# A change to a kernel

A Trainium2 kernel in raw Bass. Each change is traced through the code before it is run; then its result is given, and at the end why.

## The inputs

From the reference program:

~~~python
kernel_name = 'mk_early_fusion_d4_tok_img768_r4_f5456f'
~~~

The reference program's inputs, by name, type and shape:

~~~text
x: float32 [16, 1, 256, 256]
txt: float32 [16, 128, 192]
L0_tok_w: float32 [192, 1024]
L0_tok_b: float32 [192]
L0_attn_Wq: float32 [192, 192]
L0_attn_Wk: float32 [192, 192]
L0_attn_Wv: float32 [192, 192]
L0_ffn_router_w: float32 [8, 192]
L0_ffn_Wg: float32 [8, 768, 192]
L0_ffn_Wu: float32 [8, 768, 192]
L0_ffn_Wd: float32 [8, 192, 768]
L1_attn_Wqkv: float32 [576, 192]
L1_attn_Wproj: float32 [192, 192]
L1_attn_bproj: float32 [192]
L1_attn_s_q: float32 []
L1_attn_s_k: float32 []
L1_attn_s_v: float32 []
L1_attn_s_attn: float32 []
L1_attn_s_after: float32 []
L1_ffn_Wr: float32 [16, 192]
L1_ffn_W1: float32 [16, 192, 768]
L1_ffn_b1: float32 [16, 768]
L1_ffn_W2: float32 [16, 768, 192]
L1_ffn_b2: float32 [16, 192]
L2_attn_W_qkv: float32 [192, 576]
L2_attn_W_proj: float32 [192, 192]
L2_attn_b_proj: float32 [192]
L2_attn_gamma: float32 [192]
L2_attn_beta: float32 [192]
L2_attn_random_features: float32 [64, 16]
L2_ffn_weights_in: float32 [21, 192]
L2_ffn_weights_out: float32 [21, 192]
L3_attn_w_qkv: float32 [576, 192]
L3_attn_w_proj: float32 [192, 192]
L3_attn_b_proj: float32 [192]
L3_ffn_phi: float32 [64, 16, 192]
L3_ffn_ln_g: float32 [64, 192]
L3_ffn_ln_b: float32 [64, 192]
L3_ffn_w1: float32 [64, 192, 384]
L3_ffn_b1: float32 [64, 384]
L3_ffn_w2: float32 [64, 384, 192]
L3_ffn_b2: float32 [64, 192]
~~~

## The kernel

This version passes the check below. Parts that the changes do not touch are left out, as marked.

~~~python
from contextlib import ExitStack
import numpy as np
import concourse.bass as bass
from concourse import mybir
F32 = mybir.dt.float32
BF16 = mybir.dt.bfloat16
I32 = mybir.dt.int32
U32 = mybir.dt.uint32
ALU = mybir.AluOpType
ACT = mybir.ActivationFunctionType
AXX = mybir.AxisListType.X
B, N, D = 16, 192, 192
H2 = 96
TILES = 2 * B
T = B * N
LANES = 2
TURNS = B // LANES
HEADS, DH = 12, 16
GROUPS = 3
ROUND = 12582912.0
EPS = 1e-5
def ds(start, size):
    return bass.ds(start, size)
class Core:
    def __init__(self, nc, ctx):
        self.nc, self.ctx, self.sems = nc, ctx, []
# ... lines 27 to 30 left out
        self.ident = self.sb("ident", [128, 128])
    def sb(self, name, shape, dt=F32, ctx=None):
        return (ctx or self.ctx).enter_context(self.nc.sbuf_tensor(name, shape, dt))
    def ps(self, name, shape, ctx, dt=F32):
        return ctx.enter_context(self.nc.psum_tensor(name, shape, dt))
# ... lines 36 to 44 left out
def halves(w):
    return w.rearrange("(a p) n -> p a n", p=H2)
def embed(k, patchesT, tok_wT, tok_b, txt, visits):
    nc, h = k.nc, k.h
    PF, PT = 1024, 64
    FC = PF // 128
# ... lines 51 to 53 left out
        bias = k.sb("tok_bias", [1, D], ctx=ctx)
        zeros = k.sb("tok_zeros", [128, 8 * D], ctx=ctx)
# ... lines 56 to 59 left out
        turns = B // 2 // LANES
# ... lines 61 to 116 left out
        both, apart, squares, spread, within, var, std, warm = (
            k.sb(f"{name}_{x}", [H2, TILES], ctx=ctx) for x in ("both", "apart", "squares", "spread", "within", "var", "std", "warm"))
# ... lines 119 to 148 left out
        at = ds(b * 2 + t, 1)
        last = k.nc.vector.tensor_scalar(out[:, t:t + 1, :], k.h[:, at, :], k.mean[:, at], k.rstd[:, at],
                                         ALU.subtract, ALU.mult)
    return last
def turn(pe, k, out, rows):
    for dh in range(2):
        for th in range(2):
            last = pe.transpose(out[:, dh * N + th * H2:dh * N + th * H2 + H2],
                                rows[:, th, dh * H2:dh * H2 + H2], k.ident[0:H2, 0:H2])
    return last
def split2(x):
    return x.rearrange("p (a n) -> p a n", a=2)
# ... lines 161 to 163 left out
        wq, wk, wv = (k.sb(f"a0_w{x}", [H2, 2, D], ctx=ctx) for x in "qkv")
        def lanes(name, shape, dt=F32):
            return [k.sb(f"a0_{name}{u}", shape, dt, ctx=ctx) for u in range(LANES)]
        rows, xT, qT, kT, v = (lanes(x, [H2, 2, D]) for x in ("rows", "xT", "qT", "kT", "v"))
        prob, probT = (lanes(x, [H2, 2, N]) for x in ("prob", "probT"))
        nmax, psum_, den, rden = (lanes(x, [H2, 2]) for x in ("nmax", "psum", "den", "rden"))
        bank = [[k.ps(f"a0_bank{u}{j}", [128, 512], ctx) for j in range(4)] for u in range(LANES)]
        S = {x: k.sem(f"a0_{x}") for x in (
            "w_in", "rows", "turned", "xT", "qkv", "qT", "kT", "v", "scores", "nmax", "prob", "probs_turned",
            "probT", "out", "den", "rden", "added")}
# ... lines 174 to 247 left out
                    nc.vector.tensor_copy(probT[u][:], view(u, 1)).then_inc(S["probT"], 1)
# ... lines 249 to 260 left out
FC = FF // 128
# ... lines 262 to 268 left out
        rows = [k.sb(f"{name}_rows{u}", [H2, 2, D], ctx=ctx) for u in range(LANES)]
        xT = [k.sb(f"{name}_xT{u}", [H2, 2, D], ctx=ctx) for u in range(LANES)]
        pT = [k.ps(f"{name}_pT{u}", [128, 512], ctx) for u in range(LANES)]
        pL = [k.ps(f"{name}_pL{u}", [128, 512], ctx) for u in range(LANES)]
        w_in, rowed, turned, copied, kept, scored, logged = (
            k.sem(f"{name}_{x}") for x in ("w_in", "rowed", "turned", "copied", "kept", "scored", "logged"))
# ... lines 275 to 334 left out
        gap, e, den, rden = (small(x) for x in ("gap", "e", "den", "rden"))
# ... lines 336 to 341 left out
        before = k.ps(f"{name}_before", [128, 512], ctx)
        total = k.ps(f"{name}_total", [128, 512], ctx)
        step, counted, to_exp, exped, masked, summed = (
            k.sem(f"{name}_{x}") for x in ("step", "counted", "to_exp", "exped", "masked", "summed"))
# ... lines 346 to 450 left out
        rows = [k.sb(f"{name}_g{u}", [H2, 2, E], ctx=ctx) for u in range(LANES)]
# ... lines 452 to 454 left out
        w_in, rowed, turned, copied, summed = (k.sem(f"{name}_g{x}") for x in ("w_in", "rowed", "turned", "copied", "summed"))
# ... lines 456 to 501 left out
def experts(k, name, visits, answers, expert_of, E, w_in1, w_in2, w_down, b1):
# ... lines 503 to 506 left out
    with ExitStack() as ctx:
        def two(x, shape):
            return [k.sb(f"{name}_{x}{r}", shape, ctx=ctx) for r in range(2)]
        w1, wd = two("w1_", [H2, 2, FF]), two("wd_", [128, FC, D])
        w2 = two("w2_", [H2, 2, FF]) if gated else None
        bias = None if gated else two("b1_", [128, FC])
        rows, xT = two("vrows", [128, RC, D]), two("vxT", [H2, 2, ROWS])
# ... lines 514 to 518 left out
        loaded = [k.sem(f"{name}_loaded{r}") for r in range(2)]
        rowed = [k.sem(f"{name}_vrowed{r}") for r in range(2)]
        stored = [k.sem(f"{name}_vstored{r}") for r in range(2)]
        turned, copied, lifted, gates, hidden, lowered, outed = (
            k.sem(f"{name}_v{x}") for x in ("turned", "copied", "lifted", "gates", "hidden", "lowered", "outed"))
# ... lines 524 to 570 left out
        def _(act):
            with act.Fori(0, NT // 2) as i:
# ... lines 573 to 575 left out
                for r in range(2):
                    n = i * 2 + r
                    for j in range(FC):
# ... lines 579 to 582 left out
                        else:
                            nc.scalar.activation(hid[r][:, j, :], pg[j % 3][:, 0:ROWS], ACT.Gelu,
                                                 bias=bias[r][:, j:j + 1]).then_inc(hidden, 1)
# ... lines 586 to 608 left out
def collect(k, name, answers, wts, place_of, parts=4):
    nc, h = k.nc, k.h
    with ExitStack() as ctx:
        got = [k.sb(f"{name}_got{r}", [H2, TILES, D], ctx=ctx) for r in range(2)]
        come = [k.sem(f"{name}_come{p}") for p in range(parts)]
        scaled, added = k.sem(f"{name}_scaled"), k.sem(f"{name}_added")
# ... lines 615 to 624 left out
        def _(dve):
            for p in range(parts):
                at = slice(p * n, p * n + n)
# ... lines 628 to 653 left out
PAD = GROUPS * 128
ROUNDS = 4
HR = HEADS // ROUNDS
def head_rows(x, hd):
    j = hd % 4
    return x[32 * j:32 * j + 32, hd // 4, :]
def project_padded(pe, bank, v_bank, xT, wqk, wv):
    for g in range(GROUPS):
        for which in range(2):
            c = which * PAD + g * 128
            for d in range(2):
                pe.matmul(bank[:, g, which * N:which * N + N], wqk[:, d, c:c + 128], xT[:, d, :],
                          start=(d == 0), stop=(d == 1))
    for t in range(2):
        for d in range(2):
            last = pe.matmul(v_bank[0:H2, t * D:t * D + D], xT[:, d, t * H2:t * H2 + H2], wv[:, d, :],
                             start=(d == 0), stop=(d == 1))
    return last
def times_turned(pe, out, turned_rows, w):
    for t in range(2):
        for d in range(2):
            last = pe.matmul(out[:, t, :], turned_rows[:, d, t * H2:t * H2 + H2], w[:, d, :],
                             start=(d == 0), stop=(d == 1))
    return last
def attention1(k, wqk_src, wv_src, wproj_src, bias_src, steps_src):
    nc, h = k.nc, k.h
    LO, HI, TOP = -4.0, 3.0, 7.0
    with ExitStack() as ctx:
        wqk = k.sb("a1_wqk", [H2, 2, 2 * PAD], ctx=ctx)
        wv = k.sb("a1_wv", [H2, 2, D], ctx=ctx)
        wp = k.sb("a1_wp", [H2, 2, D], ctx=ctx)
        bias = k.sb("a1_bias", [H2, D], ctx=ctx)
# ... lines 686 to 690 left out
        rows, xT = lanes("rows", [H2, 2, D]), lanes("xT", [H2, 2, D])
        qk_s, qk_c = lanes("qk_s", [128, 2 * GROUPS, N]), lanes("qk_c", [128, 2 * GROUPS, N])
        qk = lanes("qk", [128, 2 * GROUPS, N], BF16)
# ... lines 694 to 696 left out
        at = lanes("at", [H2, HR, 2 * N], BF16)
        o_s, o_c, o = lanes("o_s", [H2, 2, D]), lanes("o_c", [H2, 2, D]), lanes("o", [H2, 2, D])
        oT = lanes("oT", [H2, 2, D])
        bank = [k.ps(f"a1_bank{u}", [128, 4, 512], ctx) for u in range(LANES)]
        S = {x: k.sem(f"a1_{x}") for x in (
            "loaded", "consts", "biased", "rows", "turned", "xT", "qkv", "scaled", "clipped", "qkv_ready", "scores",
            "at_scaled", "at_clipped", "at_ready", "out", "o_scaled", "o_clipped", "o_ready", "o_turned",
            "oT", "projected")}
        block = ctx.enter_context(nc.Block())
        def both(u, j):
# ... lines 707 to 715 left out
        def _(pool):
            pool.wait_ge(S["loaded"], 80)
            with pool.Fori(0, TURNS) as i:
                for u in range(LANES):
                    pool.wait_ge(S["rows"], i * LANES + u + 1)
                    hb = h[:, ds((i * LANES + u) * 2, 2), :]
# ... lines 722 to 724 left out
        def _(pe):
            pe.wait_ge(S["loaded"], 80)
            with pe.Fori(0, TURNS) as i:
                for u in range(LANES):
                    pe.wait_ge(S["rows"], i * LANES + u + 1)
                    turn(pe, k, bank[u][0:H2, 3, :], rows[u]).then_inc(S["turned"], 1)
                for u in range(LANES):
                    pe.wait_ge(S["xT"], i * LANES + u + 1)
                    project_padded(pe, bank[u], bank[u][:, 3, :], xT[u], wqk, wv).then_inc(S["qkv"], 1)
                for r in range(ROUNDS):
                    for u in range(LANES):
                        if r == 0:
                            pe.wait_ge(S["qkv_ready"], i * LANES + u + 1)
                        for n in range(HR):
                            hd = r * HR + n
                            q, kk = (head_rows(qk[u][:, w * GROUPS:(w + 1) * GROUPS, :], hd) for w in range(2))
# ... lines 741 to 743 left out
                        last.then_inc(S["scores"], 1)
# ... lines 745 to 755 left out
                for u in range(LANES):
                    pe.wait_ge(S["o_ready"], i * LANES + u + 1)
                    turn(pe, k, bank[u][0:H2, 0, :], o[u]).then_inc(S["o_turned"], 1)
                for u in range(LANES):
                    pe.wait_ge(S["oT"], i * LANES + u + 1)
                    times_turned(pe, both(u, 1), oT[u], wp).then_inc(S["projected"], 1)
        @block.scalar
        def _(act):
            act.wait_ge(S["consts"], 2)
            with act.Fori(0, TURNS) as i:
                for u in range(LANES):
                    act.wait_ge(S["turned"], i * LANES + u + 1)
                    nc.scalar.activation(xT[u][:], both(u, 3), ACT.Copy).then_inc(S["xT"], 1)
                for u in range(LANES):
                    act.wait_ge(S["qkv"], i * LANES + u + 1)
# ... lines 771 to 773 left out
                    nc.scalar.activation(v_s[u][:], both(u, 3), ACT.Identity, scale=inv[0:H2, 2:3]).then_inc(S["scaled"], 1)
                for r in range(ROUNDS):
                    for u in range(LANES):
                        act.wait_ge(S["scores"], (i * ROUNDS + r) * LANES + u + 1)
                        nc.scalar.activation(at_s[u][:], bank[u][0:H2, 0:HR, 0:2 * N], ACT.Relu,
                                             scale=fac[0:H2, 1:2]).then_inc(S["at_scaled"], 1)
                for u in range(LANES):
                    act.wait_ge(S["out"], i * LANES + u + 1)
                    nc.scalar.activation(o_s[u][:], both(u, 3), ACT.Identity, scale=fac[0:H2, 3:4]).then_inc(S["o_scaled"], 1)
                for u in range(LANES):
                    act.wait_ge(S["o_turned"], i * LANES + u + 1)
                    nc.scalar.activation(oT[u][:], both(u, 0), ACT.Copy).then_inc(S["oT"], 1)
        @block.vector
        def _(dve):
# ... lines 788 to 790 left out
            nc.vector.reciprocal(inv[:], s[:]).then_inc(S["consts"], 1)
            nc.vector.tensor_scalar(fac[:, 0:1], s[:, 0:1], s[:, 1:2], DH ** -0.5 / N, ALU.mult, ALU.mult)
            nc.vector.tensor_scalar(fac[:, 2:3], s[:, 3:4], s[:, 2:3], None, ALU.mult).then_inc(S["clipped"], LANES)
# ... lines 794 to 796 left out
            nc.vector.tensor_scalar(fac[:, 3:4], fac[:, 2:3], inv[:, 4:5], None, ALU.mult).then_inc(S["consts"], 1)
            with dve.Fori(0, TURNS) as i:
# ... lines 799 to 804 left out
                for u in range(LANES):
                    dve.wait_ge(S["clipped"], LANES + i * LANES + u + 1)
                    rounded(qk[u][:], qk_c[u][:])
                    rounded(v[u][:], v_c[u][:]).then_inc(S["qkv_ready"], 1)
                for r in range(ROUNDS):
                    for u in range(LANES):
# ... lines 811 to 814 left out
                        nc.vector.tensor_scalar(at[u][:], at_c[u][:], ROUND, None, ALU.subtract).then_inc(S["at_ready"], 1)
                for u in range(LANES):
                    dve.wait_ge(S["o_scaled"], i * LANES + u + 1)
                    nc.vector.tensor_scalar(o_c[u][:], o_s[u][:], LO, HI, ALU.max, ALU.min).then_inc(S["o_clipped"], 1)
                for u in range(LANES):
                    dve.wait_ge(S["o_clipped"], i * LANES + u + 1)
                    rounded(o[u][:], o_c[u][:]).then_inc(S["o_ready"], 1)
                for u in range(LANES):
                    dve.wait_ge(S["projected"], i * LANES + u + 1)
                    dve.wait_ge(S["biased"], i * LANES + u + 1)
                    hb = h[:, ds((i * LANES + u) * 2, 2), :]
# ... lines 826 to 936 stand in the diff
                        for t in range(2):
                            last = pe.matmul(s_bank[:, g, t * H2:t * H2 + H2],
                                             low[:, t, 4 * g:4 * g + 4, :].rearrange("p h e -> p (h e)"),
# ... lines 940 to 957 stand in the diff
            project(0)
            all_steps(pe, step)
        @block.scalar
        def _(act):
# ... lines 962 to 1020 stand in the diff
PAIRS = HEADS // 2
def attention2(k, wqkv_src, feat_src, wproj_src, bias_src):
    nc, cent = k.nc, k.cent
    EPS_N = 1e-6 * FEATURES
    with ExitStack() as ctx:
        w = k.sb("a2_w", [H2, 2, 3 * D], ctx=ctx)
        wp = k.sb("a2_wp", [H2, 2, D], ctx=ctx)
        bias = k.sb("a2_bias", [H2, D], ctx=ctx)
# ... lines 1029 to 1032 left out
        rows, xT, qT, kT, q2, k2 = (lanes(x, [H2, 2, D]) for x in ("rows", "xT", "qT", "kT", "q2", "k2"))
        v = lanes("v", [H2, 2, HEADS, VA])
        qp = lanes("qp", [128, PAIRS, N])
        kp = lanes("kp", [H2, 2, HEADS * FEATURES])
        kv = lanes("kv", [128, PAIRS, 2 * VA])
        den, rden = lanes("den", [H2, 2, HEADS]), lanes("rden", [H2, 2, HEADS])
        o, oT, y = lanes("o", [H2, 2, D]), lanes("oT", [H2, 2, D]), lanes("y", [H2, 2, D])
        bank = [k.ps(f"a2_bank{u}", [128, 4, 512], ctx) for u in range(LANES)]
        S = {x: k.sem(f"a2_{x}") for x in (
            "loaded", "preset", "rows", "turned", "xT", "qkv", "copied", "q_feat", "qp", "k_feat", "kp", "kv_sums",
            "kv", "out", "den", "rden", "o", "o_turned", "oT", "projected", "y")}
        block = ctx.enter_context(nc.Block())
        def both(u, j):
            return split2(bank[u][0:H2, j, 0:2 * D])
        def sums(u):
            return bank[u][0:H2, 1, 0:2 * HEADS * VA].rearrange("p (t h e) -> p t h e", t=2, h=HEADS)
        @block.sync
        def _(sp):
            sp.dma_start(w[:], halves(wqkv_src)).then_inc(S["loaded"], 16)
            sp.dma_start(wp[:], halves(wproj_src)).then_inc(S["loaded"], 16)
            sp.dma_start(bias[:], bias_src.broadcast_to([H2, D])).then_inc(S["loaded"], 16)
# ... lines 1054 to 1056 left out
        def _(pool):
            for u in range(LANES):
                nc.gpsimd.memset(v[u][:], 1.0).then_inc(S["preset"], 1)
                nc.gpsimd.memset(kv[u][:], 0.0).then_inc(S["preset"], 1)
        @block.tensor
        def _(pe):
            pe.wait_ge(S["loaded"], 80)
            with pe.Fori(0, TURNS) as i:
                for u in range(LANES):
                    pe.wait_ge(S["rows"], i * LANES + u + 1)
                    turn(pe, k, bank[u][0:H2, 0, :], rows[u]).then_inc(S["turned"], 1)
                for u in range(LANES):
# ... lines 1069 to 1075 left out
                    times_turned(pe, both(u, 2), xT[u], w[:, :, 2 * D:3 * D]).then_inc(S["qkv"], 1)
# ... lines 1077 to 1109 left out
                for u in range(LANES):
                    pe.wait_ge(S["o"], i * LANES + u + 1)
                    turn(pe, k, bank[u][0:H2, 2, :], o[u]).then_inc(S["o_turned"], 1)
                for u in range(LANES):
                    pe.wait_ge(S["oT"], i * LANES + u + 1)
                    times_turned(pe, both(u, 3), oT[u], wp).then_inc(S["projected"], 1)
        @block.scalar
        def _(act):
            act.wait_ge(S["preset"], 2 * LANES)
            with act.Fori(0, TURNS) as i:
                for u in range(LANES):
                    act.wait_ge(S["turned"], i * LANES + u + 1)
                    nc.scalar.activation(xT[u][:], both(u, 0), ACT.Copy).then_inc(S["xT"], 1)
# ... lines 1123 to 1168 left out
def add_normed(k, gamma_src, beta_src, parts=4):
    nc, h, cent = k.nc, k.h, k.cent
    with ExitStack() as ctx:
# ... lines 1172 to 1174 left out
        loaded, scaled_, moved, grown = (k.sem(f"an_{x}") for x in ("loaded", "scaled_up", "moved", "grown"))
# ... lines 1176 to 1182 left out
        def _(pool):
            pool.wait_ge(loaded, 32)
            for p in range(parts):
                at = slice(p * n, p * n + n)
# ... lines 1187 to 1189 left out
        def _(dve):
# ... lines 1191 to 1196 left out
            for p in range(parts):
                at = slice(p * n, p * n + n)
# ... lines 1199 to 1201 left out
            for p in range(parts):
                at = slice(p * n, p * n + n)
# ... lines 1204 to 1208 left out
def walk_tree(k, logits, coeff):
    nc = k.nc
    LAST = NODES - 1
    with ExitStack() as ctx:
# ... lines 1213 to 1216 left out
        step, gelued = k.sem("tree_step"), k.sem("tree_gelued")
# ... lines 1218 to 1264 left out
SLOTS = EXPERTS3 * PER
# ... lines 1266 to 1272 left out
RING = 4
XA = D + 1
def slots_prepare(k, phiT, xnT, phi, token_low):
    nc = k.nc
    EPS_PHI = 1e-6
    with ExitStack() as ctx:
        sq = k.sb("sp_sq", [H2, 2, SLOTS], ctx=ctx)
        norm, root, scale = (k.sb(f"sp_{x}", [H2, 2, PER], ctx=ctx) for x in ("norm", "root", "scale"))
        rows = [k.sb(f"sp_rows{u}", [H2, 2, D], ctx=ctx) for u in range(LANES)]
        xT = [k.sb(f"sp_xT{u}", [H2, 2, D], ctx=ctx) for u in range(LANES)]
        low = [k.sb(f"sp_low{u}", [H2, 2], ctx=ctx) for u in range(LANES)]
        bank = [k.ps(f"sp_bank{u}", [128, 4, 512], ctx) for u in range(LANES)]
        S = {x: k.sem(f"sp_{x}") for x in ("loaded", "squared", "normed", "step", "rooted", "scaled", "ones", "rows",
                                          "turned", "xT", "kept", "logits", "low", "spread", "spread_kept")}
        raw = k.sb("sp_raw", [H2, 2, SLOTS], ctx=ctx)
# ... lines 1288 to 1310 left out
                    nc.gpsimd.tensor_copy(xnT[:, :, ds(b * N, N)], xT[u][:]).then_inc(S["kept"], 1)
# ... lines 1312 to 1335 left out
            nc.vector.tensor_reduce(scale[:], sq[:].rearrange("c a (n p) -> c a p n", p=PER), AXX, ALU.add).then_inc(S["step"], 1)
# ... lines 1337 to 1357 left out
def slots_ffn(k, a):
    nc, h, cent = k.nc, k.h, k.cent
    with ExitStack() as ctx:
# ... lines 1361 to 1372 left out
        warm = k.sb("s_warm", [128, 1], ctx=ctx)
# ... lines 1374 to 1377 left out
        xT = lanes("xT", [H2, 2, N])
# ... lines 1379 to 1385 left out
        rows = [y[0:H2, :, 0:D] for y in ys]
        bank = [k.ps(f"s_bank{u}", [128, 2, 512], ctx) for u in range(SL)]
        S = {x: k.sem(f"s_{x}") for x in (
            "small", "ones", "cleared", "quarter", "xT", "rows", "logits", "slot_low", "c_shifted", "dispT", "disp_turned",
            "disp", "slots", "step", "aggr", "var", "rstd", "normed", "normed_turned", "rowsT",
            "affine", "lifted", "hid", "lowered", "outT", "yT", "comb", "y_turned", "ys", "summed",
            "added", "finish")}
        loaded = [k.sem(f"s_loaded{r}") for r in range(RING)]
        block = ctx.enter_context(nc.Block())
        def pair(u, j, rows=128, n=N):
# ... lines 1396 to 1417 left out
                        nc.gpsimd.tensor_copy(xT[u][:], xnT[:, :, ds((i * SL + u) * N, N)]).then_inc(S["xT"], 1)
# ... lines 1419 to 1502 left out
        def _(act):
            act.wait_ge(S["small"], 64)
            act.wait_ge(S["ones"], SL)
            with act.Fori(0, QUARTERS) as q:
                nc.scalar.activation(warm[:], half[:, 0:1], ACT.Exp)
                with act.Fori(0, B // SL) as i:
                    for u in range(SL):
                        n = q * B + i * SL + u
                        act.wait_ge(S["c_shifted"], n + 1)
                        for c in range(QC):
                            last = nc.scalar.activation(dispT[u][:, c, :], pair(u, 0)[:, c, :], ACT.Exp,
                                                        bias=slot_low[u][:, c:c + 1], accum_out=ssum[u][:, c:c + 1])
                        last.then_inc(S["dispT"], 1)
                    for u in range(SL):
                        at = combine[:, ds(i * SL + u, 1), :, :]
# ... lines 1518 to 1538 left out
        def _(dve):
# ... lines 1540 to 1563 left out
            with dve.Fori(0, QUARTERS) as q:
                nc.vector.tensor_copy(quarter[:], phi[:, :, ds(q * QS, QS)]).then_inc(S["quarter"], 1)
                with dve.Fori(0, B // SL) as i:
# ... lines 1567 to 1576 left out
                    for u in range(SL):
# ... lines 1578 to 1581 left out
                        last.then_inc(S["step"], 1)
                        dve.wait_ge(S["step"], n + 1)
# ... lines 1584 to 1614 left out
                with dve.Fori(0, B // SL) as i:
# ... lines 1616 to 1620 left out
                    for u in range(SL):
                        n = q * B + i * SL + u
                        dve.wait_ge(S["summed"], SL + n + 1)
                        at = ds((i * SL + u) * 2, 2)
                        got = pair(u, 1, H2, XA)
                        nc.vector.tensor_tensor(cent[:, at, :], cent[:, at, :], got[:, :, 0:D], ALU.add)
                        nc.vector.tensor_tensor(total[:, at], total[:, at], got[:, :, D], ALU.add).then_inc(S["added"], 1)
            dve.wait_ge(S["added"], QUARTERS * B)
            nc.vector.reciprocal(rtotal[:], total[:]).then_inc(S["finish"], 1)
            dve.wait_ge(S["finish"], 1)
            nc.vector.tensor_tensor(cent[:], cent[:], rtotal[:].unsqueeze(2).broadcast_to([H2, TILES, D]),
                                    ALU.mult).then_inc(S["finish"], 1)
            dve.wait_ge(S["finish"], 2)
            nc.vector.tensor_tensor(h[:], h[:], cent[:], ALU.add)
def load_h(k, a):
    s = k.sem("inj")
# ... lines 1637 to 1641 left out
def build(nc, a, out, stages=99, inject=None):
    with ExitStack() as ctx:
        k = Core(nc, ctx)
        rows = tiles_of(16) * ROWS
        visits = nc.dram_tensor("visits", (rows, D), F32, kind="Internal").ap()
        steps = [
# ... lines 1648 to 1651 left out
            lambda: moe(k, "f0", 8, visits, a["L0_ffn_router_wT"], a["L0_ffn_WgT"], a["L0_ffn_WuT"], a["L0_ffn_WdT"], None, None),
            lambda: norm_stats(k, "n2"),
            lambda: attention1(k, a["L1_attn_WqkT"], a["L1_attn_WvT"], a["L1_attn_WprojT"], a["L1_attn_bproj"], a["L1_attn_steps"]),
            lambda: norm_stats(k, "n3"),
            lambda: moe(k, "f1", 16, visits, a["L1_ffn_WrT"], a["L1_ffn_W1"], None, a["L1_ffn_W2"], a["L1_ffn_b1"], a["L1_ffn_b2"]),
            lambda: norm_stats(k, "n4"),
            lambda: attention2(k, a["L2_attn_Wqkv"], a["L2_attn_features"], a["L2_attn_Wproj"], a["L2_attn_b_proj"]),
            lambda: norm_stats(k, "n5", src=k.cent),
            lambda: add_normed(k, a["L2_attn_gamma"], a["L2_attn_beta"]),
# ... lines 1661 to 1667 stand in the diff
        if inject is not None:
            steps = [lambda: embed(k, a["patchesT"], a["L0_tok_wT"], a["L0_tok_b"], a["txt"], visits), lambda: load_h(k, a)] + steps[inject:]
        for step in steps[:stages]:
            step()
            if len(nc.free_semaphores) < 60:
                k.layer_done()
        stored = k.sem("out_stored")
        block = ctx.enter_context(nc.Block())
# ... lines 1676 to 1679 left out
def layout(x):
    x = {n: np.asarray(v) for n, v in x.items()}
    P, G = 32, 8
    img = x["x"].reshape(B, G, P, G, P)
    a = {
        "patchesT": img.transpose(2, 4, 0, 1, 3).reshape(P * P, B * G * G),
        "txt": x["txt"],
        "L0_tok_wT": x["L0_tok_w"].T,
        "L0_tok_b": x["L0_tok_b"].reshape(1, D),
    }
    for n in ("Wq", "Wk", "Wv"):
        a[f"L0_attn_{n}T"] = x[f"L0_attn_{n}"].T
    for n in ("router_w", "Wg", "Wu", "Wd"):
        a[f"L0_ffn_{n}T"] = np.swapaxes(x[f"L0_ffn_{n}"], -1, -2)
    a["L1_ffn_WrT"] = x["L1_ffn_Wr"].T
    a["L1_ffn_b1"] = x["L1_ffn_b1"].reshape(16, FC, 128).transpose(0, 2, 1)
    for n in ("W1", "W2", "b2"):
        a[f"L1_ffn_{n}"] = x[f"L1_ffn_{n}"]
    def padded(w):
# ... lines 1699 to 1709 stand in the diff
    f = x["L2_attn_random_features"]
    blocks = np.zeros((2, HALF_HEADS, DH, HALF_HEADS, FEATURES), f.dtype)
    for n in range(HALF_HEADS):
        blocks[0, n, :, n, :] = f.T
        blocks[1, n, :, n, :] = -0.5
    a["L2_attn_features"] = blocks.reshape(2, H2, HALF_HEADS * FEATURES)
    a["L2_ffn_weights_inT"] = x["L2_ffn_weights_in"].T
    a["L2_ffn_weights_out"] = x["L2_ffn_weights_out"]
    a["phiT"] = x["L3_ffn_phi"].transpose(2, 0, 1).reshape(D, SLOTS)
    for n in ("w1", "w2"):
        a[n] = x[f"L3_ffn_{n}"]
    for n, c in (("ln_g", H2), ("ln_b", H2), ("b1", 128), ("b2", H2)):
        w = x[f"L3_ffn_{n}"]
        a[n] = w.reshape(EXPERTS3, -1, c).transpose(2, 1, 0)
    a["L1_attn_steps"] = np.stack([x[f"L1_attn_{n}"] for n in ("s_q", "s_k", "s_v", "s_attn", "s_after")]).reshape(1, 5)
    return {n: np.ascontiguousarray(v) for n, v in a.items()}
def kernel(**inputs):
# ... lines 1727 to 1730 left out
    aps = {n: nc.dram_tensor(f"in_{n}", v.shape, mybir.dt.from_np(v.dtype), kind="ExternalInput").ap()
# ... lines 1732 to 1736 left out
~~~

## The check

Each version is built for the chip and then run in the instruction-level simulator with its race detector on. The run must end, and the outputs must be finite and agree with the reference within bounds. A version can fail by a data race, a semaphore race, a deadlock, NaN or inf, wrong values, a read of memory that it has not written, or a refusal by the build. The simulator fills memory that was never written with NaN and refuses most reads of bytes that still belong to an earlier tile. The race detector takes semaphore waits and drains, with what follows from them, as order. Queue order serves between TensorE's matmuls and transposes, except in the row-tile case below; on another engine it does not order a compute instruction's write after an earlier compute instruction's read, whatever the distance. It also counts as data races, when nothing orders them, two engines on one PSUM bank and 32-partition quadrant, reads included; two matmuls from different row tiles of one tiling mode into one bank and quadrant; and two Pool instructions in which different Q7 cores both read or both write the same 16 partitions, the cores being counted from each operand's start partition. A wait on an engine's compute instruction covers its earlier compute instructions. Most reads of SBUF or PSUM bytes last written under another tensor's name are refused, padding included.

## Change 1, to the kernel above

~~~diff
--- before.py
+++ after.py
@@ -826,111 +826,126 @@
                     nc.vector.scalar_tensor_tensor(out=hb, in0=both(u, 1), scalar=s[0:H2, 4:5], in1=hb,
                                                    op0=ALU.mult, op1=ALU.add)
 VA = DH + 1
-def attention3(k, wqk_src, wv_src, wproj_src, bias_src):
+def attention3(k, wqk_src, wv_src, wproj_src):
     nc, h = k.nc, k.h
     SCALE = DH ** -0.5
-    RING = 3
+    S_RING, T_RING, P_RING = 3, 2, 6
     with ExitStack() as ctx:
         wqk = k.sb("a3_wqk", [H2, 2, 2 * PAD], ctx=ctx)
         wv = k.sb("a3_wv", [H2, 2, D], ctx=ctx)
-        wp = k.sb("a3_wp", [H2, 2, D], ctx=ctx)
-        bias = k.sb("a3_bias", [H2, D], ctx=ctx)
+        wp = k.sb("a3_wp", [128, GROUPS, D], ctx=ctx)
         def two(name, shape):
             return [k.sb(f"a3_{name}{u}", shape, ctx=ctx) for u in range(2)]
         rows, xT = two("rows", [H2, 2, D]), two("xT", [H2, 2, D])
-        qk, k_one = two("qk", [128, GROUPS, 2 * N]), two("k_one", [128, GROUPS, N])
-        v = two("v", [H2, 2, HEADS, VA])
-        q_low = k.sb("a3_q_low", [128, GROUPS, N], ctx=ctx)
+        k_head, v = two("k_head", [128, HEADS, N]), two("v", [H2, 2, HEADS, 32])
+        q, q_low = k.sb("a3_q", [128, GROUPS, N], ctx=ctx), k.sb("a3_q_low", [128, GROUPS, N], ctx=ctx)
         low = k.sb("a3_low", [H2, 2, HEADS, 32], ctx=ctx)
         seventeenth = k.sb("a3_seventeenth", [128, 1], ctx=ctx)
-        probT = [k.sb(f"a3_probT{r}", [H2, 2 * N], ctx=ctx) for r in range(RING)]
-        rden, o, oT = two("rden", [H2, 2, HEADS]), two("o", [H2, 2, D]), two("oT", [H2, 2, D])
-        s_bank = k.ps("a3_s_bank", [128, RING, 512], ctx)
-        t_bank = k.ps("a3_t_bank", [128, RING, 512], ctx)
-        v_bank = k.ps("a3_v_bank", [128, 512], ctx)
+        pick = k.sb("a3_pick", [128, 128], ctx=ctx)
+        warm = k.sb("a3_warm", [128, 1], ctx=ctx)
+        probT = [k.sb(f"a3_probT{r}", [H2, 2 * N], ctx=ctx) for r in range(P_RING)]
+        raw, rden, oT = (k.sb(f"a3_{x}", [128, GROUPS, N], ctx=ctx) for x in ("raw", "rden", "oT"))
+        s_bank = k.ps("a3_s_bank", [128, S_RING, 512], ctx)
+        t_bank = k.ps("a3_t_bank", [128, T_RING, 512], ctx)
+        o_bank = k.ps("a3_o_bank", [128, 2, 512], ctx)
         turns = k.ps("a3_turns", [128, 512], ctx)
         S = {x: k.sem(f"a3_{x}") for x in (
-            "loaded", "biased", "preset", "rows", "turned", "xT", "qkv", "kept", "k_one", "scores", "low", "low_turned",
-            "q_low", "scoresT", "prob", "out", "rden", "o", "o_turned", "oT", "projected", "added")}
+            "loaded", "preset", "rows", "turned", "xT", "q_in", "k_in", "v_in", "q", "k", "v", "scores", "low",
+            "low_turned", "q_low", "scoresT", "prob", "out", "raw", "spread", "rden", "oT", "projected", "added")}
         block = ctx.enter_context(nc.Block())
         both = split2(turns[0:H2, 0:2 * D])
-        sums = v_bank[0:H2, 0:2 * HEADS * VA].rearrange("p (t h e) -> p t h e", t=2, h=HEADS)
+        def thirds(bank):
+            return bank[:].rearrange("p b (a n) -> p (b a) n", n=256)[:, 0:GROUPS, 0:N]
         def all_steps(engine, step):
-            step(0, 0, True, False, True)
-            with engine.Fori(0, (B - 2) // 2) as i:
-                step(i * 2 + 1, 1, True, True, True)
-                step(i * 2 + 2, 0, True, True, True)
-            step(B - 1, 1, True, True, False)
-            step(B, 0, False, True, False)
+            step(0, 0, True, False, False, True)
+            step(1, 1, True, True, False, True)
+            with engine.Fori(0, (B - 4) // 2) as i:
+                step(i * 2 + 2, 0, True, True, True, True)
+                step(i * 2 + 3, 1, True, True, True, True)
+            step(B - 2, 0, True, True, True, True)
+            step(B - 1, 1, True, True, True, False)
+            step(B, 0, False, True, True, False)
+            step(B + 1, 1, False, False, True, False)
         @block.sync
         def _(sp):
             sp.dma_start(wqk[:], halves(wqk_src)).then_inc(S["loaded"], 16)
             sp.dma_start(wv[:], halves(wv_src)).then_inc(S["loaded"], 16)
-            sp.dma_start(wp[:], halves(wproj_src)).then_inc(S["loaded"], 16)
-            sp.dma_start(bias[:], bias_src.broadcast_to([H2, D])).then_inc(S["loaded"], 16)
+            sp.dma_start(wp[:], wproj_src.rearrange("(g p) n -> p g n", p=128)).then_inc(S["loaded"], 16)
         @block.gpsimd
         def _(pool):
             for u in range(2):
-                nc.gpsimd.memset(v[u][:], 1.0)
-            nc.gpsimd.memset(low[:], 0.0).then_inc(S["preset"], 1)
+                nc.gpsimd.memset(v[u][:], 0.0).then_inc(S["preset"], 1)
+                nc.gpsimd.memset(k_head[u][:], 0.0)
+            nc.gpsimd.memset(low[:], 0.0)
             pool.wait_ge(S["preset"], 2)
-            pool.wait_ge(S["loaded"], 64)
-            with pool.Fori(0, B // 2) as i:
-                for u in range(2):
-                    n = i * 2 + u
-                    pool.wait_ge(S["rows"], n + 1)
-                    hb = h[:, ds(n * 2, 2), :]
-                    nc.gpsimd.tensor_tensor(hb, hb, bias[:].unsqueeze(1).broadcast_to([H2, 2, D]),
-                                            ALU.add).then_inc(S["biased"], 1)
-                    pool.wait_ge(S["kept"], n + 1)
-                    nc.gpsimd.tensor_tensor(k_one[u][:], qk[u][:, :, N:2 * N],
-                                            seventeenth[:].unsqueeze(2).broadcast_to([128, GROUPS, N]),
-                                            ALU.add).then_inc(S["k_one"], 1)
+            for u in range(2):
+                nc.gpsimd.memset(v[u][:, :, :, DH:VA], 1.0).then_inc(S["preset"], 1)
         @block.tensor
         def _(pe):
             def project(u):
-                project_padded(pe, s_bank, v_bank, xT[u], wqk, wv).then_inc(S["qkv"], 1)
-            def weigh(u, hd):
-                for t in range(2):
-                    for m in range(2):
-                        last = pe.matmul(sums[:, t, hd, :], probT[hd % RING][:, m * N + t * H2:m * N + t * H2 + H2],
-                                         v[u][:, m, hd, :], start=(m == 0), stop=(m == 1))
+                for w, (sem, out) in enumerate(((S["q_in"], s_bank[:, :, 0:N]), (S["k_in"], thirds(t_bank)))):
+                    for g in range(GROUPS):
+                        c = w * PAD + g * 128
+                        for d in range(2):
+                            last = pe.matmul(out[:, g, :], wqk[:, d, c:c + 128], xT[u][:, d, :], start=(d == 0), stop=(d == 1))
+                    last.then_inc(sem, 1)
+                times_turned(pe, both, xT[u], wv).then_inc(S["v_in"], 1)
+            def weigh(u, g):
+                for m in range(2):
+                    for j in range(4):
+                        hd = 4 * g + j
+                        last = pe.matmul(thirds(o_bank)[32 * j:32 * j + 32, g, :], v[u][:, m, hd, :],
+                                         probT[hd % P_RING][:, m * N:m * N + N], start=(m == 0), stop=(m == 1),
+                                         skip_group_check=True)
                 return last
-            def step(n, u, front, back, ahead):
+            def step(n, u, front, back, late, ahead):
                 w = 1 - u
-                if ahead:
-                    pe.wait_ge(S["rows"], n + 2)
-                    if back:
-                        pe.wait_ge(S["added"], n)
-                    turn(pe, k, turns[0:H2], rows[w]).then_inc(S["turned"], 1)
-                if front:
-                    pe.wait_ge(S["kept"], n + 1)
-                if back:
-                    pe.wait_ge(S["q_low"], n)
-                    pe.wait_ge(S["k_one"], n)
-                for hd in range(HEADS):
-                    if front:
-                        if hd >= RING:
-                            pe.wait_ge(S["low"], n * HEADS + hd - RING + 1)
-                        q, kk = (head_rows(qk[u][:, :, x * N:(x + 1) * N], hd) for x in range(2))
+                for hd in range(HEADS + 2):
+                    if front and hd < HEADS:
+                        if hd == 0:
+                            pe.wait_ge(S["q"], n + 1)
+                        if hd % 3 == 0:
+                            pe.wait_ge(S["k"], n * 4 + hd // 3 + 1)
+                        if hd >= S_RING:
+                            pe.wait_ge(S["low"], n * HEADS + hd - S_RING + 1)
                         for t in range(2):
-                            last = pe.matmul(s_bank[0:H2, hd % RING, t * N:t * N + N], q[:, t * H2:t * H2 + H2], kk,
-                                             start=True, stop=True)
+                            last = pe.matmul(s_bank[0:H2, hd % S_RING, t * N:t * N + N], q[:, hd % 3, t * H2:t * H2 + H2],
+                                             k_head[u][:, hd, :], start=True, stop=True)
                         last.then_inc(S["scores"], 1)
-                    if back:
-                        if hd >= RING:
-                            pe.wait_ge(S["prob"], (n - 1) * HEADS + hd - RING + 1)
-                        q, kk = head_rows(q_low, hd), head_rows(k_one[w], hd)
+                    if back and hd >= 2:
+                        tn = hd - 2
+                        if tn == 0:
+                            pe.wait_ge(S["q_low"], n)
+                            if front:
+                                pe.wait_ge(S["k"], n * 4 + 4)
+                        if tn >= T_RING:
+                            pe.wait_ge(S["prob"], (n - 1) * HEADS + tn - T_RING + 1)
                         for m in range(2):
-                            last = pe.matmul(t_bank[0:H2, hd % RING, m * N:m * N + N], kk[:, m * H2:m * H2 + H2], q,
-                                             start=True, stop=True)
+                            last = pe.matmul(t_bank[0:H2, tn % T_RING, m * N:m * N + N],
+                                             k_head[w][:, tn, m * H2:m * H2 + H2], q_low[:, tn % 3, :], start=True, stop=True)
                         last.then_inc(S["scoresT"], 1)
-                        if hd:
-                            pe.wait_ge(S["prob"], (n - 1) * HEADS + hd)
-                            weigh(w, hd - 1)
-                if back:
-                    pe.wait_ge(S["prob"], n * HEADS)
-                    weigh(w, HEADS - 1).then_inc(S["out"], 1)
+                    if late and hd == 3:
+                        pe.wait_ge(S["oT"], n - 1)
+                        if front:
+                            pe.wait_ge(S["v"], n + 1)
+                        else:
+                            pe.wait_ge(S["added"], n - 2)
+                        for t in range(2):
+                            for g in range(GROUPS):
+                                last = pe.matmul(both[:, t, :], oT[:, g, t * H2:t * H2 + H2], wp[:, g, :],
+                                                 start=(g == 0), stop=(g == GROUPS - 1))
+                        last.then_inc(S["projected"], 1)
+                    if back and hd in (7, 11):
+                        pe.wait_ge(S["prob"], (n - 1) * HEADS + hd - 3)
+                        if hd == 7 and late:
+                            pe.wait_ge(S["rden"], n - 1)
+                        weigh(w, (hd - 7) // 4)
+                    if ahead and hd == 8:
+                        pe.wait_ge(S["rows"], n + 2)
+                        pe.wait_ge(S["v"], n + 1)
+                        if late:
+                            pe.wait_ge(S["added"], n - 1)
+                        turn(pe, k, turns[0:H2], rows[w]).then_inc(S["turned"], 1)
                 if front:
                     pe.wait_ge(S["low"], n * HEADS + HEADS)
                     for g in range(GROUPS):
@@ -940,18 +955,18 @@
                                              k.ident[0:H2, 0:H2], start=True, stop=True)
                     last.then_inc(S["low_turned"], 1)
                 if back:
-                    pe.wait_ge(S["o"], n)
-                    if ahead:
-                        pe.wait_ge(S["xT"], n + 2)
-                    turn(pe, k, turns[0:H2], o[w]).then_inc(S["o_turned"], 1)
+                    pe.wait_ge(S["prob"], n * HEADS)
+                    weigh(w, GROUPS - 1).then_inc(S["out"], 1)
                 if ahead:
                     pe.wait_ge(S["xT"], n + 2)
                     pe.wait_ge(S["q_low"], n + 1)
                     project(w)
                 if back:
-                    pe.wait_ge(S["oT"], n)
-                    times_turned(pe, both, oT[w], wp).then_inc(S["projected"], 1)
-            pe.wait_ge(S["loaded"], 64)
+                    pe.wait_ge(S["raw"], n)
+                    for g in range(GROUPS):
+                        last = pe.matmul(thirds(o_bank)[:, g, :], pick[:], raw[:, g, :], start=True, stop=True)
+                    last.then_inc(S["spread"], 1)
+            pe.wait_ge(S["loaded"], 48)
             pe.wait_ge(S["rows"], 1)
             turn(pe, k, turns[0:H2], rows[0]).then_inc(S["turned"], 1)
             pe.wait_ge(S["xT"], 1)
@@ -962,59 +977,69 @@
             def keep_x(n, u):
                 act.wait_ge(S["turned"], n + 1)
                 nc.scalar.activation(xT[u][:], both, ACT.Copy).then_inc(S["xT"], 1)
-            def keep_qkv(n, u):
-                act.wait_ge(S["qkv"], n + 1)
-                nc.scalar.activation(qk[u][:], s_bank[:, 0:GROUPS, 0:2 * N], ACT.Copy)
-                nc.scalar.activation(v[u][:, :, :, 0:DH], split2(v_bank[0:H2, 0:2 * D]).rearrange("p t (h e) -> p t h e", h=HEADS),
-                                     ACT.Copy).then_inc(S["kept"], 1)
-            def step(n, u, front, back, ahead):
+            def keep_kv(n, u):
+                act.wait_ge(S["k_in"], n + 1)
+                for j in range(4):
+                    at = slice(32 * j, 32 * j + 32)
+                    nc.scalar.activation(k_head[u][at, 3 * j:3 * j + 3, :], thirds(t_bank)[at], ACT.Identity,
+                                         bias=seventeenth[at, :]).then_inc(S["k"], 1)
+                    if j == 0:
+                        act.wait_ge(S["v_in"], n + 1)
+                        nc.scalar.activation(v[u][:, :, :, 0:DH], both.rearrange("p t (h e) -> p t h e", h=HEADS),
+                                             ACT.Copy).then_inc(S["v"], 1)
+            def step(n, u, front, back, late, ahead):
                 w = 1 - u
+                for hd in range(HEADS):
+                    if back:
+                        act.wait_ge(S["scoresT"], (n - 1) * HEADS + hd + 1)
+                        nc.scalar.activation(probT[hd % P_RING][:], t_bank[0:H2, hd % T_RING, 0:2 * N], ACT.Exp,
+                                             scale=SCALE).then_inc(S["prob"], 1)
+                    if ahead and hd == 6:
+                        keep_x(n + 1, w)
+                if back:
+                    act.wait_ge(S["out"], n)
+                    nc.scalar.activation(raw[:], thirds(o_bank), ACT.Copy).then_inc(S["raw"], 1)
                 if ahead:
-                    keep_x(n + 1, w)
-                if back:
-                    for hd in range(HEADS):
-                        act.wait_ge(S["scoresT"], (n - 1) * HEADS + hd + 1)
-                        nc.scalar.activation(probT[hd % RING][:], t_bank[0:H2, hd % RING, 0:2 * N], ACT.Exp,
-                                             scale=SCALE).then_inc(S["prob"], 1)
-                    act.wait_ge(S["o_turned"], n)
-                    nc.scalar.activation(oT[w][:], both, ACT.Copy).then_inc(S["oT"], 1)
-                if ahead:
-                    keep_qkv(n + 1, w)
-            act.wait_ge(S["preset"], 2)
-            nc.scalar.activation(rden[0][:, 0, 0:1], k.ident[0:H2, 0:1], ACT.Exp).then_inc(S["preset"], 1)
+                    keep_kv(n + 1, w)
+            act.wait_ge(S["preset"], 6)
+            nc.scalar.activation(warm[:], seventeenth[:], ACT.Exp)
             keep_x(0, 0)
-            keep_qkv(0, 0)
+            keep_kv(0, 0)
             all_steps(act, step)
         @block.vector
         def _(dve):
-            def step(n, u, front, back, ahead):
+            def keep_q(n):
+                dve.wait_ge(S["q_in"], n + 1)
+                nc.vector.tensor_copy(q[:], s_bank[:, :, 0:N]).then_inc(S["q"], 1)
+            def step(n, u, front, back, late, ahead):
                 w = 1 - u
                 if ahead:
                     normed_rows(k, rows[w], n + 1).then_inc(S["rows"], 1)
-                if front:
-                    for hd in range(HEADS):
+                for hd in range(HEADS):
+                    if front:
                         dve.wait_ge(S["scores"], n * HEADS + hd + 1)
-                        nc.vector.tensor_reduce(low[:, :, hd, DH], split2(s_bank[0:H2, hd % RING, 0:2 * N]), AXX, ALU.max,
-                                                negate=True).then_inc(S["low"], 1)
-                if back:
-                    dve.wait_ge(S["out"], n)
-                    nc.vector.reciprocal(rden[w][:], sums[:, :, :, DH]).then_inc(S["rden"], 1)
-                    dve.wait_ge(S["rden"], n)
-                    nc.vector.tensor_tensor(o[w][:].rearrange("p t (h e) -> p t h e", h=HEADS), sums[:, :, :, 0:DH],
-                                            rden[w][:].unsqueeze(3).broadcast_to([H2, 2, HEADS, DH]),
-                                            ALU.mult).then_inc(S["o"], 1)
+                        nc.vector.tensor_reduce(low[:, :, hd % 3 * 4 + hd // 3, DH], split2(s_bank[0:H2, hd % S_RING, 0:2 * N]),
+                                                AXX, ALU.max, negate=True).then_inc(S["low"], 1)
+                    if late and hd == 5:
+                        dve.wait_ge(S["projected"], n - 1)
+                        hb = h[:, ds(n * 2 - 4, 2), :]
+                        nc.vector.tensor_tensor(hb, both, hb, ALU.add).then_inc(S["added"], 1)
                 if front:
                     dve.wait_ge(S["low_turned"], n + 1)
-                    nc.vector.tensor_tensor(q_low[:], qk[u][:, :, 0:N], s_bank[:, 0:GROUPS, 0:N], ALU.add).then_inc(S["q_low"], 1)
+                    nc.vector.tensor_tensor(q_low[:], q[:], s_bank[:, :, 0:N], ALU.add).then_inc(S["q_low"], 1)
+                if ahead:
+                    keep_q(n + 1)
                 if back:
-                    dve.wait_ge(S["projected"], n)
-                    dve.wait_ge(S["biased"], n)
-                    hb = h[:, ds(n * 2 - 2, 2), :]
-                    nc.vector.tensor_tensor(hb, both, hb, ALU.add).then_inc(S["added"], 1)
+                    dve.wait_ge(S["spread"], n)
+                    nc.vector.reciprocal(rden[:], thirds(o_bank)).then_inc(S["rden"], 1)
+                    dve.wait_ge(S["rden"], n)
+                    nc.vector.tensor_tensor(oT[:], raw[:], rden[:], ALU.mult).then_inc(S["oT"], 1)
             nc.vector.tensor_reduce(seventeenth[:], k.ident[:, DH:128:32], AXX, ALU.add).then_inc(S["preset"], 1)
-            nc.vector.memset(o[0][:, 0, 0:1], 0.0).then_inc(S["added"], 1)
-            dve.wait_ge(S["preset"], 3)
+            nc.vector.tensor_copy(pick[:].rearrange("p (j e) -> p j e", e=32),
+                                  k.ident[:, DH:128:32].unsqueeze(2).broadcast_to([128, 4, 32])).then_inc(S["preset"], 1)
+            dve.wait_ge(S["preset"], 6)
             normed_rows(k, rows[0], 0).then_inc(S["rows"], 1)
+            keep_q(0)
             all_steps(dve, step)
 FEATURES = 64
 HALF_HEADS = HEADS // 2
@@ -1661,7 +1686,7 @@
             lambda: norm_stats(k, "n6"),
             lambda: tree_ffn(k, a["L2_ffn_weights_inT"], a["L2_ffn_weights_out"]),
             lambda: norm_stats(k, "n7"),
-            lambda: attention3(k, a["L3_attn_WqkT"], a["L3_attn_WvT"], a["L3_attn_WprojT"], a["L3_attn_b_proj"]),
+            lambda: attention3(k, a["L3_attn_WqkT"], a["L3_attn_WvT"], a["L3_attn_WprojT"]),
             lambda: norm_stats(k, "n8"),
             lambda: slots_ffn(k, a),
         ]
@@ -1699,11 +1724,17 @@
         z = np.zeros((2 * HEADS, 32, D), w.dtype)
         z[:, 0:DH] = w.reshape(2 * HEADS, DH, D)
         return z.reshape(2 * PAD, D).T
-    for at, qkv, proj, bias in (("L1_attn", "Wqkv", "Wproj", "bproj"), ("L3_attn", "w_qkv", "w_proj", "b_proj")):
-        a[f"{at}_WqkT"] = padded(x[f"{at}_{qkv}"][0:2 * D])
-        a[f"{at}_WvT"] = x[f"{at}_{qkv}"][2 * D:].T
-        a[f"{at}_WprojT"] = x[f"{at}_{proj}"].T
-        a[f"{at}_{bias}"] = x[f"{at}_{bias}"].reshape(1, D)
+    a["L1_attn_WqkT"] = padded(x["L1_attn_Wqkv"][0:2 * D])
+    a["L1_attn_WvT"] = x["L1_attn_Wqkv"][2 * D:].T
+    a["L1_attn_WprojT"] = x["L1_attn_Wproj"].T
+    a["L1_attn_bproj"] = x["L1_attn_bproj"].reshape(1, D)
+    w = x["L3_attn_w_qkv"][0:2 * D].reshape(2, 4, GROUPS, DH, D).transpose(0, 2, 1, 3, 4)
+    a["L3_attn_WqkT"] = padded(w.reshape(2 * D, D))
+    a["L3_attn_WvT"] = x["L3_attn_w_qkv"][2 * D:].T
+    w = np.zeros((HEADS, 32, D), x["L3_attn_w_proj"].dtype)
+    w[:, 0:DH] = x["L3_attn_w_proj"].T.reshape(HEADS, DH, D)
+    w[0, DH] = x["L3_attn_b_proj"]
+    a["L3_attn_WprojT"] = w.reshape(HEADS * 32, D)
     a["L2_attn_Wqkv"], a["L2_attn_Wproj"] = x["L2_attn_W_qkv"], x["L2_attn_W_proj"]
     for n in ("b_proj", "gamma", "beta"):
         a[f"L2_attn_{n}"] = x[f"L2_attn_{n}"].reshape(1, D)
~~~

### Trace

1. The hunks, in order.
 - Signature and allocations: the bias is dropped; `wp` becomes [128, 3, D]. `k_head`, `q`, `pick`, `warm` and `raw` are new. `v` is widened to 32 columns per head, `probT` has 6 slots, and PSUM becomes 3+2+2+1 banks.
 - Semaphores: `q_in`, `k_in`, `v_in`, `q`, `k`, `v`, `raw` and `spread` are new; `preset` gets new counts. `all_steps` gets a third pipeline stage, `late`.
 - SP: three loads, wait 48. Pool: memsets of `v`, `k_head` and `low`, a wait on `preset`, then ones into `v`.
 - PE: `project`, `weigh` and `step` are rewritten, with a spread matmul through `pick`.
 - ACT: `keep_kv`, `raw` and the exps. DVE: `keep_q`, the maxima, the residual add and the reciprocal.
 - `build` and `layout`: heads permuted for q/k, projection padded, bias placed in row DH of head 0.

2. PSUM space and bank limits. 3+2+2+1 = 8 banks, exactly what exists. `thirds` puts g=0 at bank 0 columns 0:192, g=1 at bank 0 columns 256:448, and g=2 at bank 1 columns 0:192. No output crosses a bank. Closed.

3. Head permutation. Weight slot 4g+j holds head 3j+g. ACT stores group g, quadrant j into `k_head[u][at, 3 * j:3 * j + 3, :]`, so head hd has g = hd%3 and j = hd//3. PE reads `q[:, hd % 3, ...]`, and `low` is written at `hd % 3 * 4 + hd // 3`, which is slot 4g+j. These agree. The unused quadrants of `k_head` are zeroed by Pool. Bias `seventeenth` is 1 at partition 32j+16, so the negated maximum placed there enters the second scores.

4. Output path. `weigh` writes quadrant j with 32 rows, of which row 16 is the row sum. The four `start=True` writes with m=0 hit four different quadrants; the m=1 writes follow. The Trainium skill's PSUM page says `first_mm` clears per bank and quadrant, so the j groups do not disturb each other. Group g=1 starts only after g=0 is complete and clears bits, not data. `pick` copies row 32j+16 to all rows of quadrant j. Row 16 of `oT` is den/den = 1, and `w[0, DH] = b_proj` adds the bias once. Values hold.

5. `probT` ring of 6. Head 6 overwrites slot 0. ACT waits for `scoresT` of head 6, issued at PE trip hd=8, after `weigh(w, 0)` at trip 7 read heads 0 to 3. Head 10 overwrites slot 4; its `scoresT` comes at trip 12, after `weigh(w, 1)` at trip 11. The next token's head 2 follows the last `weigh`. Closed.

6. Could ACT's `keep_x` at hd 6 hang? It waits `turned` n+2, from PE trip 8. Before that PE needs `prob` up to head index 4 (count 5), and ACT gives seven before `keep_x`. It needs `added` n-1, which DVE gives at hd 5 from `projected` at PE trip 3. That in turn needs `oT` n-1, from the end of DVE's previous step. No cycle.

7. The single `turns` bank. `v_in` of token n is read by ACT at the end of its step n-1, and in step n `projected` waits `v` n+1. DVE adds and gives `added` n-1; the turn waits on it; ACT copies `xT`; `project` waits `xT`. In the tail, step B waits `added` B-2 and step B+1 waits `added` B-1; DVE has given those in steps B-1 and B. Closed.

8. `t_bank` and `s_bank`. `k_in` overwrites `t_bank` after `prob` n*12. The next `scoresT` waits `k` n*4+4, when all four copies are done. `q_in` overwrites `s_bank` after `q_low` n+1, and scores wait `q`. The rewrite of `q` by DVE follows `q_in`, which follows `q_low`, so write after read is ordered. `o_bank`: `weigh` waits `rden` n-1, `raw` waits `out`, and spread waits `raw`. Closed.

9. `raw`, `rden` and `oT`. ACT rewrites `raw` after `out` n, which follows PE's wait for `oT` n-1. The reciprocal's rewrite of `rden` follows DVE's `projected` wait, which again follows `oT`. Closed.

10. `preset`. Pool has `memset(v[u][:], 0.0).then_inc(S["preset"], 1)` twice, then `pool.wait_ge(S["preset"], 2)`, then two memsets of 1.0 with one increment each. DVE increments the same semaphore twice at its start, after `seventeenth` and after `pick`, without waiting for Pool. The total is 2+2+2 = 6, so the waits for 6 on ACT and DVE are exact. Is the wait for 2 also exact?

11. Before that wait four increments are possible: Pool +1, +1 and DVE +1, +1. The value 2 can be reached by Pool alone, by one from each, or by DVE alone. No edge runs between DVE's two increments and Pool's wait. In the old code only two increments (the `low` memset and the reduce) could bring the count to 2, since ACT's came behind its own wait for 2, so a wait for 2 named both. Now DVE's two small instructions can satisfy it while Pool's zero memset of `v[0]` (768 elements per partition) is unfinished.

12. What rests on it: `nc.gpsimd.memset(v[u][:, :, :, DH:VA], 1.0)` writes over bytes of the earlier zero memset. The wait was to order these two. The GPSIMD page of the Trainium skill says each core starts its next share after its own previous one, and both memsets start at partition 0, so the bytes probably come out right. Yet the wait itself can be met by different increments, and that is a semaphore race whatever the bytes become.

13. Operand legality. Pool touches no PSUM. DVE's `tensor_tensor` with `both` or `s_bank` has one PSUM input. Matmul outputs start at 32j. `keep_kv` starts at 0, 32, 64, 96 on both sides. Nothing refuses here; the SBUF total cannot be formed from the printed lines.

14. Weighing. The dataflow, the rings and the values close. The one open place is `pool.wait_ge(S["preset"], 2)`, with two Pool and two unordered DVE increments able to meet it. It sits at the head of the block and exists on every schedule. The write-after-write on `v` would be a data race only as a consequence, so the forecast is a semaphore race on `preset`.

Verdict before the run: it fails with a semaphore race (chance of passing: 7 in 100).

### Result

The version failed with a semaphore race.

~~~text
SemaphoreRace: Pool (I-4938) waits for semaphore $156 a3_preset >= 2, which can be met by Pool (I-4932) (incremented it to 1), DVE (I-6206) (incremented it to 2) and also by DVE (I-6206) (incremented it to 2), DVE (I-6207) (incremented it to 4): on hardware the wait may pass after either.
~~~

## Trying a fix

Steps 10 and 11 found it: Pool (I-4938) waits for `a3_preset` >= 2, which Pool (I-4932) and DVE (I-6206) can meet. Exactly four increments can precede that wait, two from each engine, so a count of 4 names them all without another semaphore.

~~~diff
--- before.py
+++ after.py
@@ -878,5 +878,5 @@
                 nc.gpsimd.memset(k_head[u][:], 0.0)
             nc.gpsimd.memset(low[:], 0.0)
-            pool.wait_ge(S["preset"], 2)
+            pool.wait_ge(S["preset"], 4)
             for u in range(2):
                 nc.gpsimd.memset(v[u][:, :, :, DH:VA], 1.0).then_inc(S["preset"], 1)
~~~

At 4 the wait needs both zero memsets of `v` and both DVE increments; Pool's last two follow it, so no other set can meet it. DVE gives its two before waiting for 6, so no cycle arises, and 6 stays the full total. The printed rings and banks still close on a recount. What remains is a second fault hidden by this early stop, in the new pipeline or in left-out lines. Chance of passing: 88 in 100.

The patched version passed the check.

The run confirms that the wait for 4 is unambiguous in the simulator; the patched version was not run on a chip. The patch cures the race but adds more order than needed: Pool's 1.0 memsets now also wait for DVE's `seventeenth` reduce and `pick` copy, which they do not use. It gives up that overlap at setup and no part of the change. No other printed wait shows the slip.

## Why change 1 failed

An increment that a wait for at least a count did not count, and that could stand in for one it counted, is safe only when it is ordered after the wait or after the increments that the wait counted. DVE's two increments were ordered after neither. Before the change, the wait for 2 needed the increments of both the `low` memset and the reduce, and ACT's was ordered after both by its own wait for 2.

On a chip the wait could likewise pass early. What it guards is the 1.0 memset over the zeroed bytes of `v`. Both start at partition 0, and the GPSIMD page of the Trainium skill says a core starts an instruction after finishing its share of the one before, so damaged bytes are unlikely. That alone does not show that the earlier write has landed by then. Not run.

The trace in hindsight. The forecast of a semaphore race on `preset` was right. Step 11 decided it, by counting the four increments that can come before Pool's wait for 2; step 10 supplied the totals, 2+2+2 = 6. Recounted: step 6's count of 5 at trip 8 (6 - 2 + 1), step 5's trips 8 and 12 for heads 6 and 10, and step 11's 2 × 12 × 32 = 768 elements all hold. The patched version keeps the rings, banks and head permutation that steps 2 to 9 closed, and they raise no fault in the simulator. Step 12's "probably come out right" is a guess that no run settles. Step 13 left the SBUF total open because of left-out lines, and the pass settles it for the build.

To carry over. When a change adds increments to a semaphore, count for each wait every increment that can come before it; the wait is sound only if reaching its value requires all the increments it is meant to cover.
